# A change to a kernel

A Trainium2 kernel in Tile for eight cores. Each change is traced through the code before it is run; then its result is given, and at the end why.

## The inputs

From the reference program:

~~~python
kernel_name = 'mk_adj_resnorm_d1_adj_r2_5a28fe'
_drawn_inputs = setup_float32
def setup_float32(seed: int=0):
    np.random.seed(seed)
    _w = jnp.asarray
    def _rec_inputs():
        import jax
        import jax.numpy as jnp
        _gk = jax.random.key(0)
        x = 7.22e-05 + 1 * jax.random.normal(jax.random.fold_in(_gk, 1), (128, 128, 512), jnp.float32)
        _a = jax.random.bernoulli(jax.random.fold_in(_gk, 2), 0.125, (128, 128, 128))
        _a = jnp.logical_or(_a, jnp.swapaxes(_a, -1, -2))
        _a = jnp.logical_or(_a, jnp.eye(128, dtype=bool))
        _af = _a.astype(jnp.float32)
        _af = _af * jax.random.uniform(jax.random.fold_in(_gk, 3), (128, 128, 128), jnp.float32, 0.05, 4.42607)
        adj = _af
        return (x, adj)
    x, adj = _rec_inputs()
    def _L0_gnn_setup():
        import jax, jax.numpy as jnp
        import numpy as np
        NUM_HEADS = 16
        key = jax.random.key(0)
        ks = jax.random.split(key, 7)
        B, N, D = (16, 256, 512)
        return {'x': jax.random.normal(ks[0], (B, N, D), dtype=jnp.float32), 'spatial_encoding': jax.random.normal(ks[1], (B, N, N), dtype=jnp.float32), 'edge_encoding': jax.random.normal(ks[2], (B, N, N), dtype=jnp.float32), 'Wq': jax.random.normal(ks[3], (D, D), dtype=jnp.float32) * D ** (-0.5), 'Wk': jax.random.normal(ks[4], (D, D), dtype=jnp.float32) * D ** (-0.5), 'Wv': jax.random.normal(ks[5], (D, D), dtype=jnp.float32) * D ** (-0.5), 'Wo': jax.random.normal(ks[6], (D, D), dtype=jnp.float32) * D ** (-0.5)}
    _L0_gnn_all = _L0_gnn_setup()
    _L0_gnn_in = {k: v for k, v in _L0_gnn_all.items() if k in ('Wq', 'Wk', 'Wv', 'Wo')}
    del _L0_gnn_all
    return {'x': x, 'adj': adj, 'L0_gnn_Wq': _L0_gnn_in['Wq'], 'L0_gnn_Wk': _L0_gnn_in['Wk'], 'L0_gnn_Wv': _L0_gnn_in['Wv'], 'L0_gnn_Wo': _L0_gnn_in['Wo']}
def setup_float32(seed=0):
    import zlib
    import numpy as np
    out = dict(_drawn_inputs(seed))
    spreads = {}
    factors = {}
    for name, (base, spread) in spreads.items():
        noise = np.random.default_rng([zlib.crc32(name.encode()), seed]).standard_normal(out[name].shape)
        drawn = base * np.exp(spread * noise) if base else spread * noise
        out[name] = jnp.asarray(drawn.astype(out[name].dtype))
    for name, factor in factors.items():
        out[name] = (out[name] * factor).astype(out[name].dtype)
    return out
def setup_inputs():
    return {k: jnp.asarray(v).astype(jnp.bfloat16) for k, v in setup_float32(0).items()}
~~~

## The kernel

This version passes the check below.

~~~python
from concourse import mybir, bass
from concourse.masks import make_identity
from concourse.libnrt import PhysicalAddress, get_dma_mask_from_physical, logical_to_physical_core_id
ACT = mybir.ActivationFunctionType
ALU = mybir.AluOpType
BF = mybir.dt.bfloat16
F32 = mybir.dt.float32
POOL, SP = mybir.EngineType.Pool, mybir.EngineType.SP
NB, N, D, H, HD = 16, 128, 512, 16, 32
GB = 4
BIG = 1e30
def input_shard_spec():
    return {
        "x": (("core_a", "core_b", "hbm"), None, None),
        "adj": (("core_a", "core_b", "hbm"), None, None),
    }
def kernel(tc, ins, outs):
    nc = tc.nc
    out = outs[0]
    recv = nc.dram_tensor("recv_y", [8, NB, N, D], BF)
    with (
        tc.sbuf_pool(name="const", bufs=1) as const,
        tc.sbuf_pool(name="work", bufs=2) as work,
        tc.sbuf_pool(name="small", bufs=3) as small,
        tc.psum_pool(name="ps", bufs=1) as ps,
    ):
        w_raw = {}
        for i, k in enumerate(("q", "k", "v", "o")):
            w_raw[k] = const.tile([128, 4, D], BF, name=f"w_{k}")
        x_sb = const.tile([128, NB, D], BF, name="x_sb")
        adj = const.tile([128, NB, N], BF, name="adj")
        def load_w(k, eng):
            eng.dma_start(out=w_raw[k][:], in_=ins[f"L0_gnn_W{k}"].rearrange("(c p) d -> p c d", p=128))
        def load_x(g, eng):
            eng.dma_start(
                out=x_sb[:, g * GB:(g + 1) * GB, :],
                in_=ins["x"][g * GB:(g + 1) * GB].rearrange("b n d -> n b d"),
            )
        load_w("q", nc.sync)
        load_x(0, nc.sync)
        load_w("k", nc.sync)
        load_w("v", nc.sync)
        nc.sync.dma_start(out=adj[:], in_=ins["adj"].rearrange("b n m -> n b m"))
        load_w("o", nc.sync)
        for g in range(1, NB // GB):
            load_x(g, nc.sync)
        idf = const.tile([128, 128], F32, name="idf")
        make_identity(nc, idf[:])
        idb = const.tile([128, 128], BF, name="idb")
        nc.vector.tensor_copy(idb[:], idf[:])
        def psw(shape, dt, name):
            return ps.tile(shape, dt, name=name, tag="w", bufs=4)
        wt = {}
        def transpose_w(k):
            wt[k] = const.tile([128, 4, D], BF, name=f"wt_{k}")
            for half in range(2):
                p = psw([128, 2, D], BF, "wtp")
                for kk in range(2):
                    for c in range(4):
                        dk = 2 * half + kk
                        nc.tensor.transpose(p[:, kk, c * 128:(c + 1) * 128], w_raw[k][:, c, dk * 128:(dk + 1) * 128], idb[:])
                nc.vector.tensor_copy(wt[k][:, 2 * half:2 * half + 2, :], p[:])
        groups = {}
        def start_group(g):
            xT = work.tile([128, 4, GB * N], BF, name="xT")
            for half in range(2):
                p = psw([128, 2, GB * N], BF, "xtp")
                for kk in range(2):
                    for b in range(GB):
                        dk = 2 * half + kk
                        nc.tensor.transpose(p[:, kk, b * N:(b + 1) * N], x_sb[:, g * GB + b, dk * 128:(dk + 1) * 128], idb[:])
                nc.vector.tensor_copy(xT[:, 2 * half:2 * half + 2, :], p[:])
            qT = work.tile([128, 4, GB * N], BF, name="qT")
            kT = work.tile([128, 4, GB * N], BF, name="kT")
            v = work.tile([128, GB, H, HD + 1], BF, name="v")
            nc.gpsimd.memset(v[:, :, :, HD:HD + 1], 1.0)
            groups[g] = (xT, qT, kT, v)
        def project_qk(g, name, c):
            xT, qT, kT, v = groups[g]
            p = psw([128, GB * N], F32, "pp")
            for dk in range(4):
                nc.tensor.matmul(p[:], lhsT=wt[name][:, dk, c * 128:(c + 1) * 128], rhs=xT[:, dk, :], start=dk == 0, stop=dk == 3)
            if name == "q":
                nc.scalar.mul(qT[:, c, :], p[:], 0.5 * D ** -0.5)
            else:
                nc.scalar.copy(kT[:, c, :], p[:])
        def project_v(g, b):
            xT, qT, kT, v = groups[g]
            p = psw([128, D], F32, "pp")
            for dk in range(4):
                nc.tensor.matmul(p[:], lhsT=xT[:, dk, b * N:(b + 1) * N], rhs=wt["v"][:, dk, :], start=dk == 0, stop=dk == 3)
            nc.scalar.copy(v[:, b, :, 0:HD], p[:].rearrange("p (h d) -> p h d", h=H))
        mhalf = const.tile([128, 1], F32, name="mhalf")
        nc.gpsimd.memset(mhalf[:], -0.5)
        ys, state = [], {}
        def head(s):
            return 4 * (s % 4) + s // 4
        def core(b):
            g, i = divmod(b, GB)
            xT, qT, kT, v = groups[g]
            cols = slice(i * N, (i + 1) * N)
            S = [ps.tile([128, 4, N], F32, name=f"S{j}", tag=f"S{j}") for j in range(4)]
            for c in range(4):
                for j in range(4):
                    r = slice(32 * j, 32 * j + 32)
                    nc.tensor.matmul(S[j][:, c, :], lhsT=qT[r, c, cols], rhs=kT[r, c, cols], start=True, stop=True, tile_position=(32 * j, 0))
            nm = small.tile([128, H], F32, name="nm")
            P = work.tile([128, H, N], BF, name="P")
            for half in range(2):
                na = work.tile([128, 8, N], F32, name="na")
                for s in range(8):
                    j, c = divmod(8 * half + s, 4)
                    nc.vector.tensor_tensor_reduce(out=na[:, s, :], in0=S[j][:, c, :], in1=adj[:, b, :], scale=-2.0, scalar=3e38, op0=ALU.add, op1=ALU.min, accum_out=nm[:, 4 * j + c:4 * j + c + 1])
                hs = slice(8 * half, 8 * half + 8)
                nc.gpsimd.tensor_tensor(na[:], na[:], nm[:, hs].unsqueeze(2).to_broadcast([128, 8, N]), op=ALU.subtract)
                nc.scalar.activation(P[:, hs, :], na[:], ACT.Exp, scale=-1.0)
            zb = small.tile([128, H], F32, name="zb")
            nc.gpsimd.tensor_scalar(zb[:], nm[:], 0.0, BIG, op0=ALU.is_equal, op1=ALU.mult)
            state[b] = (P, zb)
        def tail(b):
            g, i = divmod(b, GB)
            xT, qT, kT, v = groups[g]
            P, zb = state.pop(b)
            PT = work.tile([128, H, N], BF, name="PT")
            o_sb = work.tile([128, H, HD], BF, name="o_sb")
            for half in range(2):
                p = psw([128, 8, N], BF, "ptp")
                for s in range(8):
                    nc.tensor.transpose(p[:, s, :], P[:, 8 * half + s, :], idb[:])
                nc.vector.tensor_copy(PT[:, 8 * half:8 * half + 8, :], p[:])
            ov = o_sb[:].rearrange("p (c j) d -> p j c d", j=4)
            for half in range(2):
                po = psw([128, 8, HD + 1], F32, "po")
                for s in range(8):
                    nc.tensor.matmul(po[:, s, :], lhsT=PT[:, 8 * half + s, :], rhs=v[:, i, head(8 * half + s), :], start=True, stop=True)
                t = small.tile([128, 8], F32, name="t")
                den = small.tile([128, 8], F32, name="den")
                sums = po[:, :, HD]
                nc.vector.scalar_tensor_tensor(t[:], sums, -127.998, zb[:, 8 * half:8 * half + 8], op0=ALU.add, op1=ALU.mult)
                nc.vector.tensor_tensor(den[:], t[:], sums, op=ALU.max)
                nc.vector.reciprocal(den[:], den[:])
                nc.vector.tensor_tensor(
                    ov[:, 2 * half:2 * half + 2], po[:, :, 0:HD].rearrange("p (j c) d -> p j c d", j=2),
                    den[:].rearrange("p (j c) -> p j c", j=2).unsqueeze(3).to_broadcast([128, 2, 4, HD]), op=ALU.mult)
            pt = psw([128, 4, N], BF, "otp")
            of = o_sb[:].rearrange("p h d -> p (h d)")
            for c in range(4):
                nc.tensor.transpose(pt[:, c, :], of[:, c * 128:(c + 1) * 128], idb[:])
            oT = work.tile([128, 4, N], BF, name="oT")
            nc.scalar.copy(oT[:], pt[:])
            py = psw([128, D], F32, "py")
            nc.tensor.matmul(py[:], lhsT=idb[:], rhs=x_sb[:, b, :], start=True, stop=False)
            for c in range(4):
                nc.tensor.matmul(py[:], lhsT=oT[:, c, :], rhs=wt["o"][:, c, :], start=False, stop=c == 3)
            st = small.tile([128, 6], F32, name="st")
            nc.vector.bn_stats(st[:], py[:])
            mv = small.tile([128, 2], F32, name="mv")
            nc.vector.bn_aggr(mv[:], st[:])
            rs = small.tile([128, 3], F32, name="rs")
            nc.gpsimd.tensor_scalar(rs[:, 0:1], mv[:, 1:2], 1e-5, 0.0, op0=ALU.add, op1=ALU.max)
            nc.gpsimd.tensor_tensor(rs[:, 1:2], rs[:, 0:1], mhalf[:], op=ALU.pow)
            nc.gpsimd.tensor_scalar(rs[:, 2:3], mv[:, 0:1], -1.0, rs[:, 1:2], op0=ALU.mult, op1=ALU.mult)
            y = const.tile([128, D], BF, name=f"y{b}")
            nc.scalar.activation(y[:], py[:], ACT.Identity, bias=rs[:, 2:3], scale=rs[:, 1:2])
            ys.append(y)
        def send(cc, bs):
            for arm in tc.SwitchCoreId([POOL, SP], n=256):
                rank = arm.logical % 8
                root = logical_to_physical_core_id(arm.logical - rank, arm.node_id_4)
                if rank == 0:
                    if bs[0] == 0:
                        cc.wait_entry_barrier(synchronizes=[recv[:]])
                    total = sum(bin(get_dma_mask_from_physical(logical_to_physical_core_id(arm.logical + r, arm.node_id_4), root)).count("1") for r in range(1, 8))
                    for b in bs:
                        nc.sync.dma_start(out=out[b], in_=ys[b][:])
                        cc.wait_inc(cc.sems[b], total, acquire=[recv[:, b]])
                        nc.sync.dma_start(
                            out=out[:].rearrange("(r b) n d -> b r (n d)", b=NB)[b, 1:8].rearrange("r (q e) -> q r e", q=16),
                            in_=recv[:, b].rearrange("r n d -> r (n d)")[1:8].rearrange("r (q e) -> q r e", q=16),
                        )
                else:
                    pa = PhysicalAddress.from_phys(root, node_id=arm.node_id_4)
                    mask = get_dma_mask_from_physical(int(arm) % 128, root)
                    for b in bs:
                        cc.remote_dma(recv[rank, b], ys[b][:], remote_sem=cc.sems[b], pid=pa.pnc, routing_id=pa.rid, dma_engine_mask=mask)
        transpose_w("q")
        start_group(0)
        for c in range(4):
            project_qk(0, "q", c)
        transpose_w("k")
        for c in range(4):
            project_qk(0, "k", c)
        with tc.collective(replica_groups=[list(range(8))], shared_outs=[recv[:]], sems=NB) as cc:
            for b in range(NB):
                g, i = divmod(b, GB)
                core(b)
                if b == 0:
                    transpose_w("v")
                    for k in range(GB):
                        project_v(0, k)
                    transpose_w("o")
                if b > 0:
                    tail(b - 1)
                if g + 1 < NB // GB:
                    if i == 0:
                        start_group(g + 1)
                    project_qk(g + 1, "q", i)
                    project_qk(g + 1, "k", i)
                    project_v(g + 1, i)
                if b > 1:
                    send(cc, [b - 2])
            tail(NB - 1)
            send(cc, [NB - 2, NB - 1])
~~~

## The check

Each version is built for the chip and then run in the instruction-level simulator with its race detector on. The run must end, and the outputs must be finite and agree with the reference within bounds. A version can fail by a data race, a semaphore race, a deadlock, NaN or inf, wrong values, a read of memory that it has not written, or a refusal by the build. The simulator fills memory that was never written with NaN and refuses most reads of bytes that still belong to an earlier tile. Tile gives a tile its slot at its first write; tiles of one tag take their slots in the order in which the code first writes them, while other ready work may be reordered; a deadlock over slots is found when the kernel is built.

## Change 1, to the kernel above

~~~diff
--- before.py
+++ after.py
@@ -49,37 +49,44 @@
         idb = const.tile([128, 128], BF, name="idb")
         nc.vector.tensor_copy(idb[:], idf[:])
         def psw(shape, dt, name):
-            return ps.tile(shape, dt, name=name, tag="w", bufs=4)
+            return ps.tile(shape, dt, name=name, tag="w", bufs=3)
         wt = {}
-        def transpose_w(k):
-            wt[k] = const.tile([128, 4, D], BF, name=f"wt_{k}")
-            for half in range(2):
+        def transpose_w(k, half):
+            if half == 0:
+                wt[k] = const.tile([128, 4, D], BF, name=f"wt_{k}")
+            if True:
                 p = psw([128, 2, D], BF, "wtp")
                 for kk in range(2):
                     for c in range(4):
                         dk = 2 * half + kk
                         nc.tensor.transpose(p[:, kk, c * 128:(c + 1) * 128], w_raw[k][:, c, dk * 128:(dk + 1) * 128], idb[:])
-                nc.vector.tensor_copy(wt[k][:, 2 * half:2 * half + 2, :], p[:])
+                (nc.vector.tensor_copy if half else nc.scalar.copy)(wt[k][:, 2 * half:2 * half + 2, :], p[:])
         groups = {}
-        def start_group(g):
+        def alloc_group(g):
             xT = work.tile([128, 4, GB * N], BF, name="xT")
-            for half in range(2):
-                p = psw([128, 2, GB * N], BF, "xtp")
-                for kk in range(2):
-                    for b in range(GB):
-                        dk = 2 * half + kk
-                        nc.tensor.transpose(p[:, kk, b * N:(b + 1) * N], x_sb[:, g * GB + b, dk * 128:(dk + 1) * 128], idb[:])
-                nc.vector.tensor_copy(xT[:, 2 * half:2 * half + 2, :], p[:])
             qT = work.tile([128, 4, GB * N], BF, name="qT")
             kT = work.tile([128, 4, GB * N], BF, name="kT")
             v = work.tile([128, GB, H, HD + 1], BF, name="v")
             nc.gpsimd.memset(v[:, :, :, HD:HD + 1], 1.0)
             groups[g] = (xT, qT, kT, v)
+        def x_transpose(g, half):
+            if half == 0:
+                alloc_group(g)
+            xT = groups[g][0]
+            p = psw([128, 2, GB * N], BF, "xtp")
+            for kk in range(2):
+                for b in range(GB):
+                    dk = 2 * half + kk
+                    nc.tensor.transpose(p[:, kk, b * N:(b + 1) * N], x_sb[:, g * GB + b, dk * 128:(dk + 1) * 128], idb[:])
+            (nc.vector.tensor_copy if half else nc.scalar.copy)(xT[:, 2 * half:2 * half + 2, :], p[:])
         def project_qk(g, name, c):
             xT, qT, kT, v = groups[g]
             p = psw([128, GB * N], F32, "pp")
             for dk in range(4):
                 nc.tensor.matmul(p[:], lhsT=wt[name][:, dk, c * 128:(c + 1) * 128], rhs=xT[:, dk, :], start=dk == 0, stop=dk == 3)
+            return p
+        def evict_qk(g, name, c, p):
+            xT, qT, kT, v = groups[g]
             if name == "q":
                 nc.scalar.mul(qT[:, c, :], p[:], 0.5 * D ** -0.5)
             else:
@@ -89,80 +96,98 @@
             p = psw([128, D], F32, "pp")
             for dk in range(4):
                 nc.tensor.matmul(p[:], lhsT=xT[:, dk, b * N:(b + 1) * N], rhs=wt["v"][:, dk, :], start=dk == 0, stop=dk == 3)
+            return p
+        def evict_v(g, b, p):
+            v = groups[g][3]
             nc.scalar.copy(v[:, b, :, 0:HD], p[:].rearrange("p (h d) -> p h d", h=H))
         mhalf = const.tile([128, 1], F32, name="mhalf")
         nc.gpsimd.memset(mhalf[:], -0.5)
-        ys, state = [], {}
+        ys = {}
         def head(s):
             return 4 * (s % 4) + s // 4
-        def core(b):
-            g, i = divmod(b, GB)
-            xT, qT, kT, v = groups[g]
-            cols = slice(i * N, (i + 1) * N)
-            S = [ps.tile([128, 4, N], F32, name=f"S{j}", tag=f"S{j}") for j in range(4)]
-            for c in range(4):
-                for j in range(4):
-                    r = slice(32 * j, 32 * j + 32)
-                    nc.tensor.matmul(S[j][:, c, :], lhsT=qT[r, c, cols], rhs=kT[r, c, cols], start=True, stop=True, tile_position=(32 * j, 0))
-            nm = small.tile([128, H], F32, name="nm")
-            P = work.tile([128, H, N], BF, name="P")
-            for half in range(2):
-                na = work.tile([128, 8, N], F32, name="na")
+        class Batch:
+            def __init__(self, b):
+                self.b = b
+                self.g, self.i = divmod(b, GB)
+            def scores(self):
+                xT, qT, kT, v = groups[self.g]
+                cols = slice(self.i * N, (self.i + 1) * N)
+                self.S = [ps.tile([128, 4, N], F32, name=f"S{j}", tag=f"S{j}") for j in range(4)]
+                for c in range(4):
+                    for j in range(4):
+                        r = slice(32 * j, 32 * j + 32)
+                        nc.tensor.matmul(self.S[j][:, c, :], lhsT=qT[r, c, cols], rhs=kT[r, c, cols], start=True, stop=True, tile_position=(32 * j, 0))
+                self.nm = small.tile([128, H], F32, name="nm")
+                self.P = work.tile([128, H, N], BF, name="P")
+                self.na = [None, None]
+            def bias_max(self, j):
+                if j % 2 == 0:
+                    self.na[j // 2] = work.tile([128, 8, N], F32, name=f"na{j // 2}")
+                na = self.na[j // 2]
+                for c in range(4):
+                    nc.vector.tensor_tensor_reduce(out=na[:, 4 * (j % 2) + c, :], in0=self.S[j][:, c, :], in1=adj[:, self.b, :], scale=-2.0, scalar=3e38, op0=ALU.add, op1=ALU.min, accum_out=self.nm[:, 4 * j + c:4 * j + c + 1])
+            def shift(self, half, eng=None):
+                na = self.na[half]
+                (eng or nc.gpsimd).tensor_tensor(na[:], na[:], self.nm[:, 8 * half:8 * half + 8].unsqueeze(2).to_broadcast([128, 8, N]), op=ALU.subtract)
+            def expo(self, half):
+                nc.scalar.activation(self.P[:, 8 * half:8 * half + 8, :], self.na[half][:], ACT.Exp, scale=-1.0)
+            def zero_rows(self):
+                self.zb = small.tile([128, H], F32, name="zb")
+                nc.gpsimd.tensor_scalar(self.zb[:], self.nm[:], 0.0, BIG, op0=ALU.is_equal, op1=ALU.mult)
+            def p_transpose(self, half):
+                if half == 0:
+                    self.PT = work.tile([128, H, N], BF, name="PT")
+                    self.o_sb = work.tile([128, H, HD], BF, name="o_sb")
+                    self.po = [None, None]
+                p = self.pt = psw([128, 8, N], BF, "ptp")
                 for s in range(8):
-                    j, c = divmod(8 * half + s, 4)
-                    nc.vector.tensor_tensor_reduce(out=na[:, s, :], in0=S[j][:, c, :], in1=adj[:, b, :], scale=-2.0, scalar=3e38, op0=ALU.add, op1=ALU.min, accum_out=nm[:, 4 * j + c:4 * j + c + 1])
-                hs = slice(8 * half, 8 * half + 8)
-                nc.gpsimd.tensor_tensor(na[:], na[:], nm[:, hs].unsqueeze(2).to_broadcast([128, 8, N]), op=ALU.subtract)
-                nc.scalar.activation(P[:, hs, :], na[:], ACT.Exp, scale=-1.0)
-            zb = small.tile([128, H], F32, name="zb")
-            nc.gpsimd.tensor_scalar(zb[:], nm[:], 0.0, BIG, op0=ALU.is_equal, op1=ALU.mult)
-            state[b] = (P, zb)
-        def tail(b):
-            g, i = divmod(b, GB)
-            xT, qT, kT, v = groups[g]
-            P, zb = state.pop(b)
-            PT = work.tile([128, H, N], BF, name="PT")
-            o_sb = work.tile([128, H, HD], BF, name="o_sb")
-            for half in range(2):
-                p = psw([128, 8, N], BF, "ptp")
+                    nc.tensor.transpose(p[:, s, :], self.P[:, 8 * half + s, :], idb[:])
+            def p_evict(self, half, copy):
+                copy(self.PT[:, 8 * half:8 * half + 8, :], self.pt[:])
+            def pv(self, half):
+                v = groups[self.g][3]
+                po = self.po[half] = psw([128, 8, HD + 1], F32, "po")
                 for s in range(8):
-                    nc.tensor.transpose(p[:, s, :], P[:, 8 * half + s, :], idb[:])
-                nc.vector.tensor_copy(PT[:, 8 * half:8 * half + 8, :], p[:])
-            ov = o_sb[:].rearrange("p (c j) d -> p j c d", j=4)
-            for half in range(2):
-                po = psw([128, 8, HD + 1], F32, "po")
-                for s in range(8):
-                    nc.tensor.matmul(po[:, s, :], lhsT=PT[:, 8 * half + s, :], rhs=v[:, i, head(8 * half + s), :], start=True, stop=True)
+                    nc.tensor.matmul(po[:, s, :], lhsT=self.PT[:, 8 * half + s, :], rhs=v[:, self.i, head(8 * half + s), :], start=True, stop=True)
+            def normalize(self, half):
+                po = self.po[half]
+                ov = self.o_sb[:].rearrange("p (c j) d -> p j c d", j=4)
                 t = small.tile([128, 8], F32, name="t")
                 den = small.tile([128, 8], F32, name="den")
                 sums = po[:, :, HD]
-                nc.vector.scalar_tensor_tensor(t[:], sums, -127.998, zb[:, 8 * half:8 * half + 8], op0=ALU.add, op1=ALU.mult)
+                nc.vector.scalar_tensor_tensor(t[:], sums, -127.998, self.zb[:, 8 * half:8 * half + 8], op0=ALU.add, op1=ALU.mult)
                 nc.vector.tensor_tensor(den[:], t[:], sums, op=ALU.max)
                 nc.vector.reciprocal(den[:], den[:])
                 nc.vector.tensor_tensor(
                     ov[:, 2 * half:2 * half + 2], po[:, :, 0:HD].rearrange("p (j c) d -> p j c d", j=2),
                     den[:].rearrange("p (j c) -> p j c", j=2).unsqueeze(3).to_broadcast([128, 2, 4, HD]), op=ALU.mult)
-            pt = psw([128, 4, N], BF, "otp")
-            of = o_sb[:].rearrange("p h d -> p (h d)")
-            for c in range(4):
-                nc.tensor.transpose(pt[:, c, :], of[:, c * 128:(c + 1) * 128], idb[:])
-            oT = work.tile([128, 4, N], BF, name="oT")
-            nc.scalar.copy(oT[:], pt[:])
-            py = psw([128, D], F32, "py")
-            nc.tensor.matmul(py[:], lhsT=idb[:], rhs=x_sb[:, b, :], start=True, stop=False)
-            for c in range(4):
-                nc.tensor.matmul(py[:], lhsT=oT[:, c, :], rhs=wt["o"][:, c, :], start=False, stop=c == 3)
-            st = small.tile([128, 6], F32, name="st")
-            nc.vector.bn_stats(st[:], py[:])
-            mv = small.tile([128, 2], F32, name="mv")
-            nc.vector.bn_aggr(mv[:], st[:])
-            rs = small.tile([128, 3], F32, name="rs")
-            nc.gpsimd.tensor_scalar(rs[:, 0:1], mv[:, 1:2], 1e-5, 0.0, op0=ALU.add, op1=ALU.max)
-            nc.gpsimd.tensor_tensor(rs[:, 1:2], rs[:, 0:1], mhalf[:], op=ALU.pow)
-            nc.gpsimd.tensor_scalar(rs[:, 2:3], mv[:, 0:1], -1.0, rs[:, 1:2], op0=ALU.mult, op1=ALU.mult)
-            y = const.tile([128, D], BF, name=f"y{b}")
-            nc.scalar.activation(y[:], py[:], ACT.Identity, bias=rs[:, 2:3], scale=rs[:, 1:2])
-            ys.append(y)
+            def o_transpose(self):
+                pt = self.ot = psw([128, 4, N], BF, "otp")
+                of = self.o_sb[:].rearrange("p h d -> p (h d)")
+                for c in range(4):
+                    nc.tensor.transpose(pt[:, c, :], of[:, c * 128:(c + 1) * 128], idb[:])
+            def o_evict(self):
+                self.oT = work.tile([128, 4, N], BF, name="oT")
+                nc.scalar.copy(self.oT[:], self.ot[:])
+            def project_o(self):
+                py = self.py = ps.tile([128, D], F32, name="py", tag="py", bufs=1)
+                nc.tensor.matmul(py[:], lhsT=idb[:], rhs=x_sb[:, self.b, :], start=True, stop=False)
+                for c in range(4):
+                    nc.tensor.matmul(py[:], lhsT=self.oT[:, c, :], rhs=wt["o"][:, c, :], start=False, stop=c == 3)
+            def stats(self):
+                st = small.tile([128, 6], F32, name="st")
+                nc.vector.bn_stats(st[:], self.py[:])
+                self.mv = small.tile([128, 2], F32, name="mv")
+                nc.vector.bn_aggr(self.mv[:], st[:])
+            def rstd(self):
+                rs = self.rs = small.tile([128, 3], F32, name="rs")
+                nc.gpsimd.tensor_scalar(rs[:, 0:1], self.mv[:, 1:2], 1e-5, 0.0, op0=ALU.add, op1=ALU.max)
+                nc.gpsimd.tensor_tensor(rs[:, 1:2], rs[:, 0:1], mhalf[:], op=ALU.pow)
+                nc.gpsimd.tensor_scalar(rs[:, 2:3], self.mv[:, 0:1], -1.0, rs[:, 1:2], op0=ALU.mult, op1=ALU.mult)
+            def apply(self):
+                y = self.y = const.tile([128, D], BF, name=f"y{self.b}")
+                nc.scalar.activation(y[:], self.py[:], ACT.Identity, bias=self.rs[:, 2:3], scale=self.rs[:, 1:2])
+                ys[self.b] = y
         def send(cc, bs):
             for arm in tc.SwitchCoreId([POOL, SP], n=256):
                 rank = arm.logical % 8
@@ -183,31 +208,88 @@
                     mask = get_dma_mask_from_physical(int(arm) % 128, root)
                     for b in bs:
                         cc.remote_dma(recv[rank, b], ys[b][:], remote_sem=cc.sems[b], pid=pa.pnc, routing_id=pa.rid, dma_engine_mask=mask)
-        transpose_w("q")
-        start_group(0)
-        for c in range(4):
-            project_qk(0, "q", c)
-        transpose_w("k")
-        for c in range(4):
-            project_qk(0, "k", c)
+        def period(p, cc):
+            cur = Batch(p) if p < NB else None
+            B[p] = cur
+            p1 = B.get(p - 1)
+            p2 = B.get(p - 2)
+            p3 = B.get(p - 3)
+            g, i = divmod(p, GB)
+            g1 = g + 1 if g + 1 < NB // GB else None
+            if cur:
+                cur.scores()
+            if p3:
+                p3.apply()
+            if p1:
+                p1.p_transpose(0)
+            if cur:
+                cur.bias_max(0)
+            if p1:
+                p1.p_evict(0, nc.vector.tensor_copy)
+            if g1 is not None:
+                pq = project_qk(g1, "q", i)
+                evict_qk(g1, "q", i, pq)
+            if p1:
+                p1.p_transpose(1)
+                p1.p_evict(1, nc.scalar.copy)
+            if cur:
+                cur.bias_max(1)
+                cur.shift(0)
+            if g1 is not None:
+                pk = project_qk(g1, "k", i)
+                evict_qk(g1, "k", i, pk)
+            if p1:
+                p1.pv(0)
+            if cur:
+                cur.bias_max(2)
+                cur.expo(0)
+                cur.bias_max(3)
+                cur.shift(1)
+                cur.zero_rows()
+            if p1:
+                p1.pv(1)
+                p1.normalize(0)
+                p1.normalize(1)
+            if p2:
+                p2.project_o()
+            if p == 0:
+                for half in range(2):
+                    transpose_w("v", half)
+                for k in range(GB):
+                    evict_v(0, k, project_v(0, k))
+                for half in range(2):
+                    transpose_w("o", half)
+            if g1 is not None:
+                pv = project_v(g1, i)
+                evict_v(g1, i, pv)
+            if i == GB - 1 and g + 2 < NB // GB:
+                x_transpose(g + 2, 0)
+                x_transpose(g + 2, 1)
+            if p1:
+                p1.o_transpose()
+            if cur:
+                cur.expo(1)
+            if p1:
+                p1.o_evict()
+            if p2:
+                p2.stats()
+                p2.rstd()
+            if p >= 3:
+                send(cc, [p - 3])
+        B = {}
         with tc.collective(replica_groups=[list(range(8))], shared_outs=[recv[:]], sems=NB) as cc:
-            for b in range(NB):
-                g, i = divmod(b, GB)
-                core(b)
-                if b == 0:
-                    transpose_w("v")
-                    for k in range(GB):
-                        project_v(0, k)
-                    transpose_w("o")
-                if b > 0:
-                    tail(b - 1)
-                if g + 1 < NB // GB:
-                    if i == 0:
-                        start_group(g + 1)
-                    project_qk(g + 1, "q", i)
-                    project_qk(g + 1, "k", i)
-                    project_v(g + 1, i)
-                if b > 1:
-                    send(cc, [b - 2])
-            tail(NB - 1)
-            send(cc, [NB - 2, NB - 1])
+            with tc.manual_schedule(engines={mybir.EngineType.PE, mybir.EngineType.DVE, mybir.EngineType.Activation, POOL}):
+                for half in range(2):
+                    transpose_w("q", half)
+                x_transpose(0, 0)
+                x_transpose(0, 1)
+                for c in range(4):
+                    evict_qk(0, "q", c, project_qk(0, "q", c))
+                for half in range(2):
+                    transpose_w("k", half)
+                for c in range(4):
+                    evict_qk(0, "k", c, project_qk(0, "k", c))
+                x_transpose(1, 0)
+                x_transpose(1, 1)
+                for p in range(NB + 3):
+                    period(p, cc)
~~~

### Trace

1. The hunks in diff order.
 - `psw` drops tag `"w"` from 4 PSUM slots to 3.
 - `transpose_w` works on one half per call, and half 0 is evicted by the Scalar engine.
 - `start_group` splits into `alloc_group` (tiles `xT`, `qT`, `kT`, `v`, plus the memset of `v`'s ones column) and `x_transpose(g, half)`.
 - `project_qk` and `project_v` return the PSUM tile, and `evict_qk` and `evict_v` empty it.
 - `core` and `tail` become methods of `Batch`. `na` splits into tags `na0` and `na1`, and `py` gets its own tag with one slot.
 - `ys` becomes a dict.
 - The loop becomes `period(p, cc)` for p = 0..18, inside `tc.manual_schedule(engines={PE, DVE, Activation, POOL})`. `send(cc, [p - 3])` is issued from p = 3.

2. PSUM space. S0..S3 are [128, 4, 128] F32, 2048 bytes per partition each, so 4 banks. Tag `"w"` has its largest tile at 2 KiB (`wtp` 2·512·2, `ptp` 8·128·2, `pp` 512·4), so 3 banks. `py` takes 1. That is 8 banks of 8, which fits.

3. SBUF. The growth is the second `na` tag, 2 × 4 KiB. Const holds about 69 KiB (raw weights 16, x 16, adj 4, transposed weights 16, the y tiles 16, identities under 1). Work holds about 70 KiB. The total is far under the limit.

4. Operands. The Scalar copies from PSUM write bf16 into SBUF, and Pool's compute still touches only SBUF (`na`, `nm`, `mv`, `rs`, `v` among others). `shift` is called without `eng`, so it stays on Pool. The memory rules hold. In `p_evict(1, nc.scalar.copy)` the arguments are output then input, matching the method body.

5. `py` with one slot. In period p, `p2.project_o()` writes `py` for batch p-2. The previous holder is batch p-3, whose last reader is `p3.apply()` on the Scalar engine near the start of the same period. `apply` needs `rs` from `p2.rstd()` of period p-1. In code order this is consistent, provided Pool reaches that `rstd`.

6. Tag `"w"` over a middle period: ptp0, pp(q), ptp1, pp(k), po0, po1, pp(v), otp. The fourth needs the slot of ptp0, emptied by DVE after `bias_max(0)`, or of pp(q), emptied by the Scalar engine, whichever is free first. po0 needs both of them emptied. po1 needs ptp1 emptied too, also Scalar. All these evictions precede their next users in code order, so three slots close on their own while the Scalar engine advances.

7. The two-slot work tags at group turnover. `alloc_group(0)` and `alloc_group(1)` run in the prologue, filling both slots of `xT` and of `v` (`v` by its memset). The third allocation comes from:
 `if i == GB - 1 and g + 2 < NB // GB: x_transpose(g + 2, 0)`
 At p = 3, i = 3, g = 0, so group 2 is allocated there.
 - `xT(2)` needs `xT(0)` free. Its last readers are the group 0 projections, the latest being `project_v(0, 3)` in period 0. Free.
 - `qT(2)` and `kT(2)` are first written in period 4 by `evict_qk(2, ...)`. `qT(0)` and `kT(0)` are last read by `scores` of batch 3 in period 3. Free.
 - `v(2)` is first written at once, by `nc.gpsimd.memset(v[:, :, :, HD:HD + 1], 1.0)`. Who reads `v(0)` last?

8. The last reader of `v(0)` is batch 3, through `rhs=v[:, self.i, head(8 * half + s), :]` in `pv`. `pv` is called as `p1.pv(0)` and `p1.pv(1)`, so batch 3's calls fall in period 4, one period after the memset was issued. The memset on Pool in period 3 therefore has to wait for matmuls of period 4. Is that only a stall, or does period 4 depend on Pool work behind the memset?

9. Pool's order around it, in period 3: `shift(0)`, `shift(1)` and `zero_rows` of batch 3; then the memset of `v(2)`; then `p2.rstd()`, where p2 is batch 1; then `send(cc, [0])`. POOL is named in `engines` of `manual_schedule`, taken here as keeping code order on the named engines, and the Trainium skill's PSUM page says the GpSimd queue is strict FIFO. So `rstd` of batch 1 stands behind the memset.

10. The Scalar engine in period 4: `p3.apply()` with p3 = batch 1 comes first, ahead of `evict_qk(2, "q", 0, pq)` and `p1.p_evict(1, nc.scalar.copy)`. `apply` reads `bias=self.rs[:, 2:3], scale=self.rs[:, 1:2]`, written by `rstd` of batch 1. It cannot start before Pool passes the memset. The Scalar queue is strict FIFO too, so the copy of PT's second half for batch 3 waits behind it.

11. PE in period 4: `p1.pv(1)` reads `self.PT[:, 8 * half + s, :]` for half 1, which only that blocked Scalar copy writes. Even `pv(0)` stops: slots of `"w"` are held by pp(q), ptp1 and, once DVE frees ptp0, pp(k). pp(q) and ptp1 await the Scalar engine, as does pp(k), so po0 has no slot.

12. The cycle: memset of `v(2)` → release of `v(0)` by `pv(1)` of batch 3 → Scalar copy of PT half 1 → `apply` of batch 1 → `rstd` of batch 1 → memset of `v(2)`. Every edge is a data dependence, a slot release or same-engine order. Does a third `v` slot exist? `work` is `bufs=2` and `v` gives no `bufs`, so no. No data values or timing enter.

13. Does the older order avoid it? There `tail(3)` runs at b = 4 before `start_group(2)`, so the last read of `v(0)` precedes the memset in program order. The change moved the allocation a period earlier and the PV read into that next period.

14. Remaining places. `nm` and `zb` have three slots with batch p's `zb` read in period p+1, which closes. `P` and `PT` have two slots, each read by the following period. The `y` tiles have separate names, and `send(cc, [p - 3])` follows `p3.apply()` in the same period. The last `period(18)` sends batch 15. The `sems` are still one per batch.

15. Weighing: the only fault found is the cycle of step 12, present at p = 3/4 on every schedule that keeps the named engines in code order. If the scheduler could move `rstd` ahead of the memset the cycle would open, but pinning these engines appears to be the point of `manual_schedule`. Slot waits are resolved while building, so the forecast is a deadlock reported there.

Verdict before the run: it deadlocks (chance of passing: 5 in 100).

### Result

The version deadlocked.

~~~text
concourse.bass_interp.DeadlockException: Deadlock detected!
Tile v_791 (needed by I-792, InstMemset from kernel.py::70) is waiting for a slot of tag 'v' (without tag= or offset=, a tile's tag is its name) of pool 'work' (bufs=2); all of that tag's slots are held by v_159, v_253.
Tile po_1250 (needed by I-1251, InstMatmult from kernel.py::151) is waiting for a slot of tag 'w' of pool 'ps' (bufs=3); all of that tag's slots are held by pp_1223, pp_1244, ptp_1229.
If the tiles on a line above must be live at the same time, raise bufs= for their tag or give some of them another tag.
Core 0, ins I-826, InstTensorScalarPtr from kernel.py::184 deadlocked waiting for instruction I-792, InstMemset from kernel.py::70 to start in instruction I-826
Core 0, ins I-827, InstTensorTensor from kernel.py::185 deadlocked waiting for instruction I-826, InstTensorScalarPtr from kernel.py::184 to complete in instruction I-827
Core 0, ins I-828, InstTensorScalarPtr from kernel.py::186 deadlocked waiting for instruction I-827, InstTensorTensor from kernel.py::185 to complete in instruction I-828
Core 0, ins I-829, BassTileSwitchBlock from kernel.py::192 deadlocked waiting for instruction I-828, InstTensorScalarPtr from kernel.py::186 to start in instruction I-829
Core 0, ins I-1205, InstActivation from kernel.py::189 deadlocked waiting for instruction I-827, InstTensorTensor from kernel.py::185 to complete in instruction I-1205
Core 0, ins I-1205, InstActivation from kernel.py::189 deadlocked waiting for instruction I-828, InstTensorScalarPtr from kernel.py::186 to complete in instruction I-1205
Core 0, ins I-1228, InstActivation from kernel.py::91 deadlocked waiting for instruction I-1205, InstActivation from kernel.py::189 to start in instruction I-1228
Core 0, ins I-1238, InstTensorCopy from kernel.py::146 deadlocked waiting for instruction I-1228, InstActivation from kernel.py::91 to start in instruction I-1238
[cut]
~~~

## Trying a fix

Step 12 names this cycle. `v_791` is group 2's tile, I-792 its memset, `v_159` and `v_253` the holders; I-826 to I-828 are batch 1's `rstd`, I-1205 its `apply`. One cure is to put the first write behind batch 3's `pv(1)`; `evict_v` of quarter 0 stands there in every later group.

~~~diff
--- before.py
+++ after.py
@@ -68,5 +68,4 @@
             kT = work.tile([128, 4, GB * N], BF, name="kT")
             v = work.tile([128, GB, H, HD + 1], BF, name="v")
-            nc.gpsimd.memset(v[:, :, :, HD:HD + 1], 1.0)
             groups[g] = (xT, qT, kT, v)
         def x_transpose(g, half):
@@ -100,4 +99,6 @@
         def evict_v(g, b, p):
             v = groups[g][3]
+            if b == 0:
+                nc.gpsimd.memset(v[:, :, :, HD:HD + 1], 1.0)
             nc.scalar.copy(v[:, b, :, 0:HD], p[:].rearrange("p (h d) -> p h d", h=H))
         mhalf = const.tile([128, 1], F32, name="mhalf")
~~~

Groups 2 and 3 now take their `v` slot in periods 4 and 8, behind `pv(1)` of batches 3 and 7, so that wait points backwards in code order. Groups 0 and 1 get their ones in period 0, before the first `pv`. No space is added. The other slot waits also point backwards. The remaining risk is a fault in the sends inside the manual schedule, which the build had not yet passed; a pass is likely. Chance of passing: 88 in 100.

The patched version passed the check.

The run confirms that deferring the memset cures the fault in the check; the patched version was not run on a chip. It gives up only the early memset of the ones column. A third `v` slot, for about 4 KiB per partition more, would let the memset stay early.

## Why change 1 failed

The deciding rule is that a tile takes its slot at its first write, and that write waits until one of its tag's slots is released; the message shows such waits. `work` gives `v` two slots, and the change pins Pool's order. Before the change, `tail(3)` stood ahead of `start_group(2)` at b = 4, so the memset came after the last reads of the tile it replaced.

On a chip. The build stops while the instructions are being ordered, so no program exists and nothing reaches a chip.

The trace in hindsight. The forecast of a deadlock was right. Steps 8 to 12 decided it. The message prints the links from `rstd` to the memset and from `apply` to `rstd`; for the memset's own wait it names only the waiting write and the two tiles that hold the slots. The passing run of the patched version bears that link out, since it moved only that write.

Step 13 is right that in the older order the last read of `v(0)` precedes the memset. Its last sentence is half false: the allocation did move a period earlier, from b = 4 to p = 3, but the PV read of batch 3 did not move, since `tail(3)` already ran at b = 4 and `pv` runs in period 4.

Step 9's "taken here as keeping code order" was an assumption about `manual_schedule`; the message's wait of `rstd` for the memset to start bears it out for Pool.

To carry over. When a change fixes engine order and moves a tile's first write ahead of the last reads of the tile whose slot it needs, check whether that write waits for those reads while work they need stands behind it on the same engine.
